# A change to a kernel

A Trainium2 kernel in raw Bass. Each change is traced through the code before it is run; then its result is given, and at the end why.

## The inputs

From the reference program:

~~~python
kernel_name = 'mk_gnn_resnorm_d2_gnn_r32_d7d7f8'
~~~

The reference program's inputs, by name, type and shape:

~~~text
x: float32 [3125, 256]
src: int32 [50000]
dst: int32 [50000]
L0_gnn_W0: float32 [256, 512]
L0_gnn_b0: float32 [256]
L0_gnn_W1: float32 [256, 512]
L0_gnn_b1: float32 [256]
L1_gnn_W_self: float32 [256, 256]
L1_gnn_W_neigh: float32 [256, 256]
~~~

## The kernel

This version passes the check below. Parts that the changes do not touch are left out, as marked.

~~~python
from contextlib import ExitStack
import concourse.bass as bass
from concourse import mybir
N, E, F = 3125, 50000, 256
P = 125
NT = N // P
CH = E // P
PARTS = ((0, 112), (112, P))
BOTH = 16 * len(PARTS)
SLAB = N + 3
G = 4
W = 25
WT = P // W
NW = N // W
QW = 5
QKEY = NT * QW
QN = N // QW
QJ = 2
QS = P
SETS = [(0, 7), (7, 13), (13, 19), (19, 25)]
FILLS = len(SETS)
EW = 5 * P
EWP = EW + 3
XC = [0, 7, 13, 19, 25]
PICKS = [(0, 125), (125, QN)]
OWN = {1: [0], 2: [1], 3: [2, 3]}
OWN.update((_t, [_t]) for _t in range(4, NT))
PACK = 128
KEEP = 4
KEY = NT * W
B0W = 13
EQ, EG = 4, CH // 4
YS = 2.0 ** 10
NSC = 8
NST = 16
PC = P + 1
REG = NT * PC
HELD = 8
CR = 6
ZG = 5
MAXK = 32
TINY = 2.0 ** -16
EPS = 1e-5
NEG = -3.0e38
ROUND = 12582912.0
TG = [4, 8, 5, 8]
TG0 = [0, 4, 12, 17]
DG = [(0, 9), (9, 17), (17, 25)]
F32, F16, I32, U16 = mybir.dt.float32, mybir.dt.float16, mybir.dt.int32, mybir.dt.uint16
ALU = mybir.AluOpType
ACT = mybir.ActivationFunctionType
X = mybir.AxisListType.X
ds = bass.ds
def gnn(nc, x, src, dst, w0, b0, w1, b1, wself, wneigh, out):
    ctx = ExitStack()
    with ctx:
        sem_names = set()
        def sem(name):
            assert name not in sem_names
            sem_names.add(name)
            return ctx.enter_context(nc.semaphore(name))
        class Arena:
            def __init__(self, at, end):
                self.at, self.end = (at + 31) // 32 * 32, end
            def __call__(self, name, shape, dt):
                size = 2 if dt in (F16, U16) else 4
                for n in shape[1:]:
                    size *= n
                t = nc.alloc_sbuf_tensor_at(name, shape, dt, offset=self.at)
                self.at += (size + 31) // 32 * 32
                assert self.at <= self.end, (name, self.at, self.end)
                return t
# ... lines 73 to 104 left out
        own = bld("own", [P, 2, 2 * F], F32)
# ... lines 106 to 108 left out
        iota16 = bld("iota16", [P, KEY], F16)
        woff = bld("woff", [P, NW], F32)
# ... lines 111 to 127 left out
        warm = held[5]("warm", [128, 640], F16)
# ... lines 129 to 144 left out
        before = pre("before", [EG, EQ, QN], F16)
# ... lines 146 to 160 left out
        inc_f = pre("inc_f", [P, CH], F32)
        rev_f = pre("rev_f", [P, CH], F32)
        wcol = pre("wcol", [P, 1], F32)
# ... lines 164 to 197 left out
        c_dram = nc.dram_tensor("c_dram", (NT, P, N), F16).ap()
        wparts_dram = nc.dram_tensor("wparts_dram", (2, 128, 8 * F), F16).ap()
        own_dram = nc.dram_tensor("own_dram", (NT, P, F), F32).ap()
        own1_dram = nc.dram_tensor("own1_dram", (NT, P, F), F32).ap()
        z_dram = nc.dram_tensor("z_dram", (NT, P, F), F32).ap()
        x_t = x.rearrange("(t p) f -> t p f", p=P)
        out_t = out.rearrange("(t p) f -> t p f", p=P)
        pair = [ctx.enter_context(nc.psum_tensor(f"pair{i}", [128, 8, 128], F32)) for i in range(2)]
        both = [t[:, :, :].rearrange("p (b w) c -> p b (w c)", b=2) for t in pair]
        bank = [pair[i // 2][:, 4 * (i % 2):4 * (i % 2) + 4, :].rearrange("p w c -> p (w c)") for i in range(4)]
        bank += [ctx.enter_context(nc.psum_tensor(f"bank{i}", [128, 512], F32)) for i in range(4, 8)]
        tr16 = [bank[4 + i][:, :].bitcast(F16).rearrange("p (k c) -> p k c", c=128) for i in range(2)]
        xp = bank[7][:, 0:2 * P].rearrange("p (c n) -> p c n", c=2)
        agg, dense = bank[0:3], bank[3:5]
        out3 = [bank[i] for i in (7, 2, 0, 1, 5, 6, 3, 4)]
        const_ready = sem("const_ready")
        src_loaded, dst_loaded, dst_more = sem("src_loaded"), sem("dst_loaded"), sem("dst_more")
        floats_ready, pieces_in, pieces_ready = sem("floats_ready"), sem("pieces_in"), sem("pieces_ready")
        x_loaded, w_loaded, wn_loaded, b_loaded = [sem(f"x_loaded{i}") for i in range(4)], sem("w_loaded"), sem("wn_loaded"), sem("b_loaded")
        warm_ready, edge_keys, win_lims, lims_rows = sem("warm_ready"), sem("edge_keys"), sem("win_lims"), sem("lims_rows")
        keys_t, lims_b, rows_t = sem("keys_t"), sem("lims_b"), sem("rows_t")
        diag_ready = sem("diag_ready")
        wt_psum, wt_copied = sem("wt_psum"), sem("wt_copied")
        stat_ready, stat_psum, stat_red, stat_row = sem("stat_ready"), sem("stat_psum"), sem("stat_red"), sem("stat_row")
        scale_row, scale_psum, scale_ready = sem("scale_row"), sem("scale_psum"), sem("scale_ready")
        table_ready, w_sums = sem("table_ready"), sem("w_sums")
        before_ready, firsts_b, pick_ready, picked = sem("before_ready"), sem("firsts_b"), sem("pick_ready"), sem("picked")
        firsts_copied = sem("firsts_copied")
        row_copied, cols_ready, cols_copied = sem("row_copied"), sem("cols_ready"), sem("cols_copied")
        squared = sem("squared")
        count_ready, counted, matched_ready = sem("count_ready"), sem("counted"), sem("matched_ready")
        slow_step, win_rows, bound_step = sem("slow_step"), sem("win_rows"), sem("bound_step")
        unscale_ready, tree_step = sem("unscale_ready"), sem("tree_step")
        win_hot, win_done, win_read = sem("win_hot"), sem("win_done"), sem("win_read")
# ... lines 232 to 234 left out
        win_free, tr_done, tr_free = sem("win_free"), sem("tr_done"), [sem("tr_free0"), sem("tr_free1")]
# ... lines 236 to 257 left out
        def halves(i):
            if i < 2:
                out = w_parts[0][:, i].rearrange("p q (a f) -> p q a f", a=2)
                return out[:, 0], out[:, 1], w_t[1][:, i::2, :], scales[:, 4:5]
            at = (i - 2) * F
            out = w_parts[1][:, :, :, at:at + F]
            return out[:, :, 0, :], out[:, :, 1, :], (ws_nat, wn_nat)[i - 2][:, :, :], scales[:, 3 + i:4 + i]
        def home(T):
            return (T + 1) % NT
        block = ctx.enter_context(nc.Block())
        @block.sync
        def _(sp):
            def load_edges(j, e, first, more):
                by_row = e.rearrange("(p c) -> p c", c=EQ * P)
                sp.dma_start(edges_i[:, j, 0:EQ * P], by_row).then_inc(first, 16)
                sp.dma_start(edges_i[0:EG - 1, j, EQ * P:EW], by_row[1:EG, 0:P]).then_inc(more, 16)
                sp.dma_start(edges_i[EG - 1:EG, j, EQ * P:EW], by_row[0:1, 0:P]).then_inc(more, 16)
# ... lines 275 to 278 left out
            def load_x_piece(c):
                for lo, hi in PARTS:
                    sp.dma_start(xs32[lo:hi, XC[c]:XC[c + 1], :], x.rearrange("(t p) f -> p t f", p=P)[lo:hi, XC[c]:XC[c + 1]]
                                 ).then_inc(x_loaded[c], 16)
# ... lines 283 to 290 left out
            def store_slab(t):
                sp.wait_ge(slab_ready, t + 1)
                for lo, hi in PARTS:
                    sp.dma_start(c_dram[t, lo:hi, :], slab[t % 2][lo:hi, 0:N]).then_inc(slab_stored[t % 2], 16)
            def store_own(t):
                if t:
                    sp.wait_ge(own_copied, t + 2)
                else:
                    sp.wait_ge(own_scaled, 1)
                sp.dma_start(own_dram[t], own[:, t % 2, 0:F]).then_inc(own_stored[t % 2], 16)
            for t in range(NT - 1):
                if t == 2:
# ... lines 303 to 316 left out
            def load_w(l):
                sp.dma_start(w_lay[:, :, :, :].rearrange("p h q f -> p (h q f)"), wparts_dram[l]).then_inc(w_in[l], 16)
            def load_bias(l, b):
                sp.dma_start(bias_sb[:, :], b.rearrange("(o f) -> o f", o=1).broadcast_to([P, F])
                             ).then_inc(bias_loaded[l], 16)
            def load_own(l, T):
                k = l * NT + T
                if k > 1:
                    sp.wait_ge(t2_ready, k - 1)
                if l:
                    sp.wait_ge(own1_stored, 16 * T + 16)
                else:
                    sp.wait_ge(own_stored[T % 2], 16 * (T // 2 + 2))
                sp.dma_start(own_in[k % 2][:, :], (own_dram, own1_dram)[l][T]).then_inc(own_loaded[k % 2], 16)
            def turn(i):
                sp.wait_ge(y_ready if i >= NT else lo_ready, i % NT + 1)
                if i > 1:
                    sp.wait_ge(mm_done, i - 1)
                sp.dma_start_transpose(tr_sb[i % 2][:, :, :], part[i % 2][:, :]).then_inc(turned[i % 2], 16)
            def store_own1(T):
                sp.wait_ge(own1_copied, T + 1)
                sp.dma_start(own1_dram[T], own_st[:, :]).then_inc(own1_stored, 16)
# ... lines 339 to 352 left out
            def load_x(T):
                if T > 1:
                    sp.wait_ge(x_read, T - 1)
                sp.dma_start(x_in[T % 2][:, :], x_t[T]).then_inc(x_in_loaded[T % 2], 16)
            def load_c(T):
                if T >= CR:
                    sp.wait_ge(c_loaded[T % CR], BOTH * (T // CR))
                for lo, hi in PARTS:
                    sp.dma_start(region[home(T)][lo:hi, 0:N], c_dram[T, lo:hi, :]).then_inc(c_loaded[T % CR], 16)
            def store_z(T):
                sp.wait_ge(z_copied, T + 1)
                sp.dma_start(z_dram[T], z_st[T % 2][:, :]).then_inc(z_stored[T % 2], 16)
# ... lines 365 to 391 left out
            def load_z(g):
                sp.dma_start(zt[:, g * ZG:(g + 1) * ZG, :], z_dram[g * ZG:(g + 1) * ZG].rearrange("t p f -> p t f")
                             ).then_inc(z_loaded[g], 16)
# ... lines 395 to 404 left out
        def _(pool):
            nc.gpsimd.iota(win_row[:, :], [[1, QN]], base=0, channel_multiplier=0,
                           allow_small_or_imprecise_dtypes=True).then_inc(win_rows, 1)
            nc.gpsimd.memset(ones_h[:, :], 1.0).then_inc(win_rows, 1)
            nc.gpsimd.iota(chunk_no[:, :], [[1, EQ]], base=0, channel_multiplier=EQ,
                           allow_small_or_imprecise_dtypes=True).then_inc(const_ready, 1)
            nc.gpsimd.iota(minus_row[:, :], [[-1, QN]], base=0, channel_multiplier=0,
                           allow_small_or_imprecise_dtypes=True).then_inc(const_ready, 1)
            nc.gpsimd.memset(ones_row[:, :], 1.0).then_inc(const_ready, 1)
            nc.gpsimd.memset(quint[:, EW:EWP], 0.0).then_inc(const_ready, 1)
            nc.gpsimd.memset(piece[:, :, EW:EWP], 0.0).then_inc(const_ready, 1)
            nc.gpsimd.memset(shift128[:, :], float(PACK)).then_inc(const_ready, 1)
            nc.gpsimd.memset(identf[:, :], 0.0).then_inc(pool_step, 1)
            nc.gpsimd.memset(ident16[:, :], 0.0).then_inc(pool_step, 1)
            pool.wait_ge(pool_step, 2)
            nc.gpsimd.memset(identx[:, :], 0.0).then_inc(pool_step, 1)
            pool.wait_ge(pool_step, 3)
            for m, n in ((identf, 128), (ident16, PC), (identx, P)):
                nc.gpsimd.affine_select(out=m[:, :], in_=m[:, :], compare_op=ALU.not_equal, fill=1.0, base=0,
                                        pattern=[[-1, n]], channel_multiplier=1).then_inc(const_ready, 1)
            nc.gpsimd.memset(stat[:, :], 0.0).then_inc(const_ready, 1)
            nc.gpsimd.iota(iota128[:, :], [[1, 128]], base=0, channel_multiplier=0,
                           allow_small_or_imprecise_dtypes=True).then_inc(const_ready, 1)
            nc.gpsimd.memset(ones16[:, :], 1.0).then_inc(const_ready, 1)
            nc.gpsimd.memset(epsy[:, :], EPS / YS ** 2).then_inc(const_ready, 1)
            nc.gpsimd.memset(epsb[:, :], EPS).then_inc(const_ready, 1)
            for i in range(2):
                nc.gpsimd.memset(slab[i][:, N:SLAB], 0.0).then_inc(const_ready, 1)
            nc.gpsimd.memset(onesf[:, :], 1.0).then_inc(const_ready, 1)
            nc.gpsimd.memset(onesq[:, :], 1.0).then_inc(const_ready, 1)
            nc.gpsimd.iota(iota16[:, :], [[1, KEY]], base=0, channel_multiplier=0,
                           allow_small_or_imprecise_dtypes=True).then_inc(const_ready, 1)
            nc.gpsimd.iota(woff[:, :], [[KEY, NW]], base=0, channel_multiplier=0,
                           allow_small_or_imprecise_dtypes=True).then_inc(const_ready, 1)
            nc.gpsimd.iota(inc_f[:, :], [[1, EQ], [EQ, EG]], base=1, channel_multiplier=0,
                           allow_small_or_imprecise_dtypes=True).then_inc(const_ready, 1)
            nc.gpsimd.iota(rev_f[:, :], [[-1, EQ], [-EQ, EG]], base=CH, channel_multiplier=0,
                           allow_small_or_imprecise_dtypes=True).then_inc(const_ready, 1)
            nc.gpsimd.iota(wcol[:, :], [[0, 1]], base=0, channel_multiplier=1,
                           allow_small_or_imprecise_dtypes=True).then_inc(const_ready, 1)
            pool.wait_ge(const_ready, 9)
            pool.wait_ge(ws_loaded, 16)
            for c in range(2):
                w_eye = ws_nat[:, c, c * 128:(c + 1) * 128]
                nc.gpsimd.tensor_tensor(w_eye, w_eye, identf[:, :], ALU.add).then_inc(eye_added, 1)
            steps = [3]
            def step(ins):
                steps[0] += 1
                ins.then_inc(pool_step, 1)
                pool.wait_ge(pool_step, steps[0])
            def split_a0(t):
                pool.wait_ge(own_copied, t + 2)
                if t == 0:
                    pool.wait_ge(scale_ready, 1)
                    nc.gpsimd.tensor_tensor(own[:, 0, :], own[:, 0, :], scales[0:P, 1:2].broadcast_to([P, 2 * F]), ALU.mult
                                            ).then_inc(own_scaled, 1)
                    pool.wait_ge(own_scaled, 1)
                a0 = own[:, t % 2, F:2 * F]
                nc.gpsimd.tensor_copy(xs[:, t, 0:F], a0).then_inc(a0_hi, 1)
                pool.wait_ge(a0_hi, t + 1)
                nc.gpsimd.tensor_tensor(xs[:, t, F:2 * F], a0, xs[:, t, 0:F], ALU.subtract).then_inc(a0_split, 1)
            pool.sem_inc(a0_split, 2)
            for t in range(NT):
                split_a0(t)
            def add_bias(k):
                pool.wait_ge(own_loaded[k % 2], 16 * (k // 2 + 1))
                nc.gpsimd.tensor_tensor(own_in[k % 2][:, :], own_in[k % 2][:, :], bias_sb[:, :], ALU.add).then_inc(own_biased, 1)
            for done in tr_free:
                pool.wait_ge(done, 2 * NT + 1)
            pool.wait_ge(a0_split, NT + 2)
            for i, t in enumerate(part):
                nc.gpsimd.memset(t[96:128, :], 0.0).then_inc(part_zeroed, 1)
                pool.wait_ge(part_zeroed, i + 1)
            pool.wait_ge(bias_loaded[0], 16)
            nc.gpsimd.tensor_tensor(bias_sb[:, :], bias_sb[:, :], scales[0:P, 1:2].broadcast_to([P, F]), ALU.mult
                                    ).then_inc(bias_scaled, 1)
            pool.wait_ge(bias_scaled, 1)
            for T in range(NT):
                add_bias(T)
            def y_low(T):
                pool.wait_ge(y_high, T + 1)
                out = part[(NT + T) % 2][0:P, :]
                nc.gpsimd.tensor_tensor(out[:, F:2 * F], t2[(NT + T) % 2][:, :], out[:, 0:F], ALU.subtract).then_inc(y_ready, 1)
            def sp_low(T):
                pool.wait_ge(sp_high, T + 1)
                nc.gpsimd.tensor_tensor(xs[:, T, F:2 * F], work[T % 2][:, :], xs[:, T, 0:F], ALU.subtract).then_inc(sp_ready, 1)
            pool.wait_ge(bias_loaded[1], 16)
            add_bias(NT)
            for T in range(NT):
                if T + 1 < NT:
                    add_bias(NT + T + 1)
                y_low(T)
                if T > 2:
                    sp_low(T - 3)
            for T in range(NT - 3, NT):
                sp_low(T)
        NCONST = 23
        @block.vector
        def _(dve):
            done = [0]
            def step(ins):
                done[0] += 1
                ins.then_inc(dve_step, 1)
                dve.wait_ge(dve_step, done[0])
            v = nc.vector
            def whole_part(out, given, size, step):
                step(v.tensor_scalar(out, given, 1.0 / size, 0.5 / size - 0.5, ALU.mult, ALU.add))
                step(v.tensor_scalar(out, out, ROUND, -ROUND, ALU.add, ALU.add))
            def noted(ins):
                done[0] += 1
                ins.then_inc(dve_step, 1)
                return done[0]
            v.memset(warm[:, :], 1.0).then_inc(warm_ready, 1)
            dve.wait_ge(dst_loaded, 16)
            step(v.tensor_copy(ends[:, 0, :], edges_i[:, 1, P - 1:EQ * P:P]))
# ... lines 520 to 533 left out
            dve.wait_ge(firsts_copied, 2)
            dve.wait_ge(const_ready, 1)
            for g in range(EQ):
                v.tensor_scalar(pick[:, g, :], firsts[:, :], chunk_no[:, g:g + 1], None, ALU.is_equal).then_inc(pick_ready, 1)
            def unpack(k):
                lo, hi = PICKS[k]
                dve.wait_ge(row_copied, k + 1)
                step(v.scalar_tensor_tensor(held_row[:, :, lo:hi], row[:, :, lo:hi], float(PACK * PACK - PACK), row[:, :, lo:hi],
                                            ALU.is_lt, ALU.mult))
                step(v.tensor_tensor(fold[:, lo:hi], held_row[:, 0, lo:hi], held_row[:, 1, lo:hi], ALU.add))
                step(v.tensor_scalar(row_key[:, lo:hi], fold[:, lo:hi], 1.0 / PACK, -0.49, ALU.mult, ALU.add))
                v.tensor_scalar(row_key[:, lo:hi], row_key[:, lo:hi], ROUND, -ROUND, ALU.add, ALU.add).then_inc(cols_ready, 1)
                dve.wait_ge(cols_ready, 2 * k + 1)
                v.scalar_tensor_tensor(row_src[:, lo:hi], row_key[:, lo:hi], -float(PACK), fold[:, lo:hi],
                                       ALU.mult, ALU.add).then_inc(cols_ready, 1)
            def count(k):
                lo, hi = PICKS[k]
                step(v.tensor_scalar(row_hit[:, lo:hi], row_key[:, lo:hi], 1.0, None, ALU.min))
                v.tensor_reduce(hits[:, k:k + 1], row_hit[:, lo:hi], X, ALU.add).then_inc(count_ready, 1)
            def quick_hots(t, k):
                lo, hi = SETS[k]
                n = 2 * (hi - lo)
                if t:
                    dve.wait_ge(win_done, FILLS * (t - 1) + k + 1)
                iota = iota128[:, :].rearrange("p (o a d) -> p o a d", o=1, d=2).broadcast_to([QS, n, 64, 2])
                job = jobs[:, NT * t + lo:NT * t + hi].rearrange("p w g (o d) -> p (w g) o d", o=1).broadcast_to([QS, n, 64, 2])
                v.tensor_tensor(hots[k][:, :, :, :].rearrange("p w g (a d) -> p (w g) a d", d=2), iota, job, ALU.is_equal
                                ).then_inc(win_hot, 1)
            def clear_tr():
                for m in (bank[4], bank[5]):
                    v.memset(m[:, :].rearrange("p (k c) -> p k c", c=64)[:, :, P // 2:64], 0.0).then_inc(tr_cleared, 1)
            dve.wait_ge(w_loaded, 32)
            dve.wait_ge(const_ready, 10)
            def sum_w(l, h):
                at = 6 + 2 * l + h
                v.tensor_reduce(stat[:, at:at + 1], w_nat[:, l, h, :], X, ALU.add, apply_absolute_value=True).then_inc(w_sums, 1)
            def largest_wn():
                dve.wait_ge(wn_loaded, 16)
                v.tensor_reduce(stat[:, 12:14], wn_nat[:, :, :], X, ALU.max, apply_absolute_value=True
                                ).then_inc(stat_ready, 1)
            def largest_ws():
                dve.wait_ge(b_loaded, 16)
                v.tensor_reduce(stat[:, 14:16], bcol[:, :].rearrange("p (h o) -> p h o", o=1), X, ALU.max,
                                apply_absolute_value=True).then_inc(stat_ready, 1)
                dve.wait_ge(eye_added, 2)
                v.tensor_reduce(stat[:, 10:12], ws_nat[:, :, :], X, ALU.max, apply_absolute_value=True
                                ).then_inc(stat_ready, 1)
            sum_w(0, 0)
            sum_w(0, 1)
            sum_w(1, 0)
            unpack(0)
            dve.wait_ge(const_ready, NCONST)
            dve.wait_ge(cols_copied, 2)
            quick_hots(0, 0)
            quick_hots(0, 1)
            clear_tr()
            dve.wait_ge(cols_ready, 2)
            count(0)
            quick_hots(0, 2)
            quick_hots(0, 3)
            sum_w(1, 1)
            largest_wn()
            unpack(1)
            dve.wait_ge(cols_ready, 4)
            count(1)
            quick_hots(1, 0)
            quick_hots(1, 1)
            dve.wait_ge(counted, 1)
            v.tensor_copy(matched[:, :], bank[5][0:1, 0:1]).then_inc(matched_ready, 1)
            quick_hots(1, 2)
            quick_hots(1, 3)
            largest_ws()
            def general_table():
                count = [0]
                def step(ins):
                    count[0] += 1
                    ins.then_inc(slow_step, 1)
                    dve.wait_ge(slow_step, count[0])
                dve.wait_ge(win_hot, 2 * FILLS)
                dve.wait_ge(win_done, FILLS)
                by_chunk = [edges_f[:, j, 0:EQ * P].rearrange("p (g q) -> p g q", g=EQ) for j in range(2)]
                whole_part(hi_f[:, 1], by_chunk[1], W, step)
                whole_part(hi_f[:, 0], by_chunk[0], P, step)
                step(v.scalar_tensor_tensor(key[:, :, :], hi_f[:, 1], float(NT * W - W), by_chunk[1], ALU.mult, ALU.add))
                step(v.scalar_tensor_tensor(srcp[:, :, :], hi_f[:, 0], -float(P), by_chunk[0], ALU.mult, ALU.add))
                step(v.scalar_tensor_tensor(key[:, :, :], hi_f[:, 0], float(W), key[:, :, :], ALU.mult, ALU.add))
                v.engine_nop().then_inc(edge_keys, 2)
                step(v.tensor_reduce(wlim[:, 1, :], hi_f[:, 1], X, ALU.max))
                step(v.tensor_reduce(wlim[:, 0, :], hi_f[:, 1], X, ALU.min))
                for j in range(2):
                    for g in range(EQ):
                        last = v.tensor_scalar(wdiag[:, j, g, :], identf[0:EG, 0:EG], wlim[:, j, g:g + 1], None, ALU.mult)
                last.then_inc(diag_ready, 1)
                dve.wait_ge(keys_t, 1)
                step(v.memset(key_t[:, CH:CH + G], -1.0))
                step(v.memset(srcp_t[:, CH:CH + G], 0.0))
                for out, b in ((srcp_t, bank[0]), (key_t, bank[1])):
# ... lines 631 to 651 left out
            def bound_rows():
                dve.wait_ge(stat_psum, 1)
                v.tensor_reduce(stat_r[:, 0:1], bank[6][0:NST, 0:128], X, ALU.max).then_inc(stat_red, 1)
                v.tensor_reduce(stat_r[:, 1:2], bank[6][0:NST, 0:128], X, ALU.add).then_inc(stat_red, 1)
            def bounds():
                count = [0]
                def step(ins):
                    count[0] += 1
                    ins.then_inc(bound_step, 1)
                    dve.wait_ge(bound_step, count[0])
# ... lines 662 to 677 left out
            def scales_out():
                dve.wait_ge(scale_psum, 1)
                v.tensor_copy(scales[:, :], bank[6][:, 32:32 + 2 * NSC]).then_inc(scale_ready, 1)
                dve.wait_ge(scale_ready, 1)
                v.tensor_tensor(unscale[:, 0:2], scales[:, NSC:NSC + 2], scales[:, NSC + 3:NSC + 5], ALU.mult
                                ).then_inc(unscale_ready, 1)
                v.tensor_scalar(unscale[:, 2:4], scales[:, NSC + 5:NSC + 7], 1.0 / YS, None, ALU.mult
                                ).then_inc(unscale_ready, 1)
                dve.wait_ge(unscale_ready, 2)
                v.tensor_tensor(unscale[:, 4:6], unscale[:, 0:2], scales[:, 1:NSC:6], ALU.mult).then_inc(unscale_ready, 1)
                v.tensor_tensor(unscale[:, 6:7], unscale[:, 3:4], scales[:, 2:3], ALU.mult).then_inc(unscale_ready, 1)
            def w_low(i):
                dve.wait_ge(w_hi, i + 1)
                hi, lo, w, by = halves(i)
                v.scalar_tensor_tensor(lo, w, by, hi, ALU.mult, ALU.subtract).then_inc(w_split, 1)
            def tr_copy(t, g):
                dve.wait_ge(tr_done, 4 * t + g + 1)
                v.tensor_copy(ct[:, TG0[g]:TG0[g] + TG[g], t, :], tr16[1][0:P, 0:TG[g], 0:PC]).then_inc(tr_free[1], 1)
# ... lines 696 to 711 left out
                def step(ins):
                    count[0] += 1
                    ins.then_inc(tree_step, 1)
                    dve.wait_ge(tree_step, count[0])
# ... lines 716 to 725 left out
                v.tensor_tensor(deg16[T % 2][:, 1, :], tree2[:, 0:PC], deg16[T % 2][:, 0, :], ALU.subtract).then_inc(deg_split, 1)
            def first_trees():
                for free in tr_free:
                    dve.wait_ge(free, 2 * NT + 1)
                sum_tree(0)
                sum_tree(1)
            dve.wait_ge(matched_ready, 1)
            total = dve.value_load(matched[0:1, 0:1], min_val=0, max_val=E)
            with dve.If(total > E - 1):
                for t in range(1, NT):
                    more = t + 1 < NT
                    if more:
                        quick_hots(t + 1, 0)
                    if t == 1:
                        bound_rows()
                    if t == 2:
                        dve.wait_ge(cols_copied, 4)
                    tr_copy(t - 1, 1)
                    if more:
                        quick_hots(t + 1, 1)
                    if t == 2:
                        scales_out()
                    if 3 < t < 6:
                        w_low(2 * t - 8)
                    if more:
                        quick_hots(t + 1, 2)
                    if t == 1:
                        bounds()
                    if more:
                        quick_hots(t + 1, 3)
                    tr_copy(t - 1, 3)
# ... lines 757 to 777 left out
            def invert(T):
                dve.wait_ge(deg_done, T + 1)
                step(v.tensor_scalar(rdeg[0][:, T:T + 1], bank[7][0:P, T:T + 1], 1.0, None, ALU.max))
                step(v.reciprocal(rdeg[0][:, T:T + 1], rdeg[0][:, T:T + 1]))
                v.tensor_scalar(rdeg[1][:, T:T + 1], rdeg[0][:, T:T + 1], scales[0:P, NSC + 7:NSC + 8], None, ALU.mult
                                ).then_inc(deg_ready, 1)
            def first_half(l, T):
                k = l * NT + T
                dve.wait_ge(own_biased, k + 1)
                dve.wait_ge(deg_ready, T + 1)
                dve.wait_ge(agg_done, k + 1)
                return noted(v.scalar_tensor_tensor(t2[k % 2][:, :], agg[k % 3][0:P, 0:F], rdeg[l][:, T:T + 1],
                                                      own_in[k % 2][:, :], ALU.mult, ALU.add))
            def second_half(l, T):
                k = l * NT + T
                v.scalar_tensor_tensor(t2[k % 2][:, :], agg[k % 3][0:P, F:2 * F], rdeg[l][:, T:T + 1], t2[k % 2][:, :],
                                       ALU.mult, ALU.add).then_inc(t2_ready, 1)
            def a1_low(T):
                dve.wait_ge(a1_hi, T + 1)
                v.scalar_tensor_tensor(a1[:, T, F:2 * F], dense[T % 2][0:P, F:2 * F], unscale[0:P, 5:6], a1[:, T, 0:F],
                                       ALU.mult, ALU.subtract).then_inc(a1_lo, 1)
# ... lines 799 to 817 left out
            def largest(T, r):
                b = T % 2
                if r == 0:
                    dve.wait_ge(hn_ready, T + 1)
                    if T > 1:
                        dve.wait_ge(sp_ready, T - 1)
                else:
                    dve.wait_ge(dve_step, replaced[T])
                found[T] = noted(v.max(m8[b][:, :], (work if r else hn)[b][:, :]))
            def replace(T, r):
                b = T % 2
                dve.wait_ge(dve_step, found[T])
                replaced[T] = noted(v.match_replace(work[b][:, :], m8[b][:, :], (work if r else hn)[b][:, :], NEG))
            def keep_largest(T):
                b = T % 2
                dve.wait_ge(dve_step, replaced[T])
                v.scalar_tensor_tensor(work[b][:, :], work[b][:, :], NEG, hn[b][:, :], ALU.is_equal, ALU.mult
                                       ).then_inc(sparse_ready, 1)
# ... lines 836 to 880 left out
                dve.wait_ge(n3_read, T + 1)
                step(v.bn_stats(st6[b][:, :], z))
                v.bn_aggr(mv[b][:, :], st6[b][:, :]).then_inc(var3, 1)
                dve.wait_ge(sd3, T + 1)
                step(v.reciprocal(sd[b][:, 1:2], sd[b][:, 0:1]))
                v.tensor_scalar(z, z, mv[b][:, 0:1], sd[b][:, 1:2], ALU.subtract, ALU.mult).then_inc(o_ready, 1)
        @block.scalar
        def _(act):
            a = nc.scalar
            act.sem_inc(win_free, 2)
            for free in tr_free:
                act.sem_inc(free, 1)
            act.sem_inc(own_copied, 1)
            for i in range(2):
                act.sem_inc(own_stored[i], 16)
            def as_float(j, n):
                a.activation(edges_f[:, j], edges_i[:, j], ACT.Copy).then_inc(floats_ready, 1)
                act.wait_ge(floats_ready, n)
            act.wait_ge(dst_loaded, 16)
            act.wait_ge(dst_more, 32)
            as_float(1, 1)
            act.wait_ge(src_loaded, 48)
            as_float(0, 2)
            act.wait_ge(firsts_b, 2)
            a.activation(firsts[:, 0:4 * P], bank[0][0:EG, 0:4 * P], ACT.Copy).then_inc(firsts_copied, 1)
            a.activation(firsts[:, 4 * P:QN], bank[1][0:EG, 0:P], ACT.Copy).then_inc(firsts_copied, 1)
            act.wait_ge(pieces_in, 2)
            a.activation(piece[:, 1, 0:EW], row_no[:, :], ACT.Copy, scale=1.0 / PACK ** 2).then_inc(pieces_ready, 1)
            act.wait_ge(pieces_in, 3)
            a.activation(piece[:, 0, 0:EW], slot_no[:, :], ACT.Copy, scale=1.0 / PACK).then_inc(pieces_ready, 1)
            def weights_out(l, h):
                act.wait_ge(wt_psum, 2 * l + h + 1)
                b = bank[6 + h]
                a.activation(w_t[l][:, :, h * 128:(h + 1) * 128],
                             b[:, :].rearrange("p (c o) -> p c o", c=4), ACT.Copy).then_inc(wt_copied, 1)
            def slots_out(k):
                lo, hi = PICKS[k]
                act.wait_ge(picked, k + 1)
                given = both[1][0:P, :, 0:hi - lo] if k else bank[4][0:P, 0:2 * hi].rearrange("p (b w) -> p b w", b=2)
                a.activation(row[:, :, lo:hi], given,
                             ACT.Relu, bias=shift128[:, :], scale=float(PACK ** 2)).then_inc(row_copied, 1)
            def jobs_out(k):
                lo, hi = PICKS[k]
                for g, m in ((1, row_key), (0, row_src)):
                    act.wait_ge(cols_ready, 2 * k + 2 - g)
                    a.activation(jobs[:, lo:hi, g, :], m[:, lo:hi].rearrange("p (w o) -> p w o", o=1).broadcast_to([QS, hi - lo, 2]),
                                 ACT.Copy).then_inc(cols_copied, 1)
            def square_x(c):
                act.wait_ge(x_loaded[c], BOTH)
                if c:
                    act.wait_ge(squared, c)
                n = (XC[c + 1] - XC[c]) * F
                a.activation(x_junk[:, 0:n], xs32[:, XC[c]:XC[c + 1], :].rearrange("p t f -> p (t f)"), ACT.Square, scale=TINY,
                             accum_out=stat[0:P, c:c + 1]).then_inc(squared, 1)
            def quick_copy(t, f):
                act.wait_ge(win_done, FILLS * t + f + 1)
                if f == 0 and t > 1:
                    act.wait_ge(slab_stored[t % 2], BOTH * (t // 2))
                lo, hi = SETS[f]
                n = hi - lo
                a.activation(slab3[t % 2][:, :, lo * QW:hi * QW].rearrange("p b (w d) -> p b w d", d=QW),
                             pair[f % 2][0:P, 0:n, 0:QKEY].rearrange("p w (b d) -> p b w d", d=QW),
                             ACT.Copy).then_inc(slab_ready if f == FILLS - 1 else win_read, 1)
            weights_out(0, 0)
            weights_out(0, 1)
            slots_out(0)
            act.wait_ge(const_ready, 10)
            square_x(0)
            jobs_out(0)
# ... lines 950 to 958 left out
            def win_copy(t, par, u):
# ... lines 960 to 968 left out
                a.activation(out1, bank[2 * q + 1][0:P, 0:(NT - B0W) * W].rearrange("p (b d) -> p b d", d=W),
                             ACT.Copy).then_inc(win_free, 1)
                if u == WT - 1:
                    act.wait_ge(win_free, w + 3)
                    act.sem_inc(slab_ready, 1)
            def tr_copy(t, g):
                act.wait_ge(tr_done, 4 * t + g + 1)
                a.activation(ct[:, TG0[g]:TG0[g] + TG[g], ds(t, 1), :].rearrange("p b o s -> p (b o) s"),
                             tr16[g % 2][0:P, 0:TG[g], 0:PC], ACT.Copy).then_inc(tr_free[g % 2], 1)
            def own_t(t):
                act.wait_ge(own_tp, t + 1)
                a.activation(x_t32[:, :, :], xp, ACT.Copy).then_inc(own_tcopied, 1)
            def own_first():
                act.wait_ge(own_done, 1)
                a.activation(own[:, 0, :], bank[6][0:P, :], ACT.Copy).then_inc(own_copied, 1)
            def own_copy(t, par, m):
                act.wait_ge(own_done, t + 1)
                act.wait_ge(scale_ready, 1)
                act.wait_ge(own_stored[par], 16 * m + 16)
                act.wait_ge(a0_split, t + 1)
                a.activation(own[:, par, :], bank[6][0:P, :], ACT.Copy, scale=scales[0:P, 1:2]).then_inc(own_copied, 1)
            def w_high(i):
                act.wait_ge(eye_added, 2)
                hi, _, w, by = halves(i)
                a.activation(hi, w, ACT.Copy, scale=by).then_inc(w_hi, 1)
            def quick_copies():
                quick_copy(0, FILLS - 1)
                square_x(3)
                for t in range(1, NT):
                    own = OWN[t]
                    quick_copy(t, 0)
                    if t == 1:
                        own_t(0)
                    tr_copy(t - 1, 0)
                    quick_copy(t, 1)
                    if t > 2:
                        own_copy(own[0], own[0] % 2, own[0] // 2)
                        if t + 1 < NT:
                            own_t(own[0] + 1)
                    if 3 < t < 6:
                        w_high(2 * t - 8)
                    quick_copy(t, 2)
                    tr_copy(t - 1, 2)
                    if 3 < t < 6:
                        w_high(2 * t - 7)
                    if t == HELD:
                        act.wait_ge(w_stored, 32)
                    quick_copy(t, 3)
                    if t == 1:
# ... lines 1018 to 1030 left out
                def two_tiles(m, own0):
                    t = m * 2 + 1
                    for par, tt, own_out in ((1, t, own0), (0, t + 1, own_copy)):
                        for u in range(WT):
                            win_copy(tt, par, u)
                            if u < 4:
                                tr_copy(tt - 1, u)
                            if u == 1:
                                own_t(tt - 1)
                            if u == 4:
                                own_out(tt - 1, 1 - par, m)
# ... lines 1042 to 1053 left out
            with act.If(total < E):
                square_x(3)
                act.wait_ge(win_read, FILLS - 1)
                act.wait_ge(table_ready, 1)
                copies()
                own_t(NT - 1)
                own_copy(NT - 1, 0, NT // 2)
            def part_free(i):
                if i > 1:
                    act.wait_ge(turned[i % 2], 16 * (i // 2))
            def h_high(T):
                act.wait_ge(t2_ready, T + 1)
                part_free(T)
                a.activation(part[T % 2][0:P, 0:F], t2[T % 2][:, :], ACT.Relu).then_inc(hi_ready, 1)
            def own1_out(T):
                act.wait_ge(mm_done, T + 1)
                if T:
                    act.wait_ge(own1_stored, 16 * T)
                ps = dense[T % 2]
                a.activation(own_st[:, :], ps[0:P, 0:F], ACT.Copy, scale=unscale[0:P, 1:2]).then_inc(own1_copied, 1)
                a.activation(a1[:, T, 0:F], ps[0:P, F:2 * F], ACT.Copy, scale=unscale[0:P, 5:6]).then_inc(a1_hi, 1)
            def degree(T, k):
                lo, hi = DG[k]
                if T or k:
                    act.wait_ge(deg_summed, len(DG) * T + k)
                a.activation(unread[:, 0:(hi - lo) * P].rearrange("p (b s) -> p b s", s=P), ct[:, lo:hi, T, 0:P], ACT.Copy, accum_out=deg_part[:, T, k:k + 1]).then_inc(deg_summed, 1)
            act.wait_ge(slab_stored[0], BOTH * 13)
            act.wait_ge(slab_stored[1], BOTH * 12)
# ... lines 1082 to 1105 left out
            def dense_out(T):
                act.wait_ge(mm_done, NT + T + 1)
                ps = dense[(NT + T) % 2]
                if T > 1:
                    act.wait_ge(sparse_ready, T - 1)
                a.activation(hn[T % 2][:, :], ps[0:P, F:2 * F], ACT.Copy, scale=unscale[0:P, 6:7]).then_inc(hn_ready, 1)
                if T > 1:
                    act.wait_ge(z_stored[T % 2], 16 * (T // 2))
                a.activation(z_st[T % 2][:, :], ps[0:P, 0:F], ACT.Copy, scale=unscale[0:P, 2:3]).then_inc(z_copied, 1)
            def root(T):
                act.wait_ge(var_ready, T + 1)
                a.activation(sd[T % 2][:, 0:1], mv[T % 2][:, 1:2], ACT.Sqrt, bias=epsy[:, :], scale=1.0 / YS ** 2
                             ).then_inc(sd_ready, 1)
            def y_high_part(T):
                act.wait_ge(normed, T + 1)
                part_free(NT + T)
                a.activation(part[(NT + T) % 2][0:P, 0:F], t2[(NT + T) % 2][:, :], ACT.Copy).then_inc(y_high, 1)
            def sp_high_part(T):
                act.wait_ge(sparse_ready, T + 1)
                a.activation(xs[:, T, 0:F], work[T % 2][:, :], ACT.Copy).then_inc(sp_high, 1)
            for T in range(NT):
                if T > 1:
# ... lines 1128 to 1141 left out
        def _(pe):
            mm = nc.tensor.matmul
            def keep_clock(b, n):
                for _i in range(n):
                    mm(b[:, :], warm[:, 0:128], warm[:, 128:640], start=True, stop=True, skip_group_check=True)
            pe.wait_ge(warm_ready, 1)
            keep_clock(bank[3], 14)
            for g in range(EQ):
# ... lines 1150 to 1155 left out
            def weights_t(l, h):
                for c in range(4):
                    last = nc.tensor.transpose(bank[6 + h][:, c * 128:(c + 1) * 128],
                                               w_nat[:, l, h, c * 128:(c + 1) * 128], identf[:, :])
                last.then_inc(wt_psum, 1)
            keep_clock(bank[3], 8)
            pe.wait_ge(w_loaded, 32)
            pe.wait_ge(const_ready, 7)
            weights_t(0, 0)
            weights_t(0, 1)
            pe.wait_ge(firsts_copied, 2)
            pe.wait_ge(const_ready, 5)
            keep_clock(bank[3], 4)
            for k, (lo, hi) in enumerate(PICKS):
# ... lines 1170 to 1185 left out
            def fill(t, f):
                n = FILLS * t + f
                pe.wait_ge(win_hot, n + 1)
                if n == 1:
                    pe.wait_ge(row_copied, 2)
                if n >= 2:
# ... lines 1192 to 1194 left out
                    else:
                        pe.wait_ge(win_read, (FILLS - 1) * t2 + f2 + 1)
                for u in range(SETS[f][1] - SETS[f][0]):
                    last = mm(pair[f % 2][:, u, 0:QKEY], hots[f][:, u, 0, :], hots[f][:, u, 1, 1:QKEY + 1], start=True, stop=True,
# ... lines 1199 to 1207 left out
            pe.wait_ge(count_ready, 2)
            pe.wait_ge(const_ready, NCONST)
            for k in range(2):
                last = mm(bank[5][0:1, 0:1], hits[:, k:k + 1], onesq[:, 0:1], start=k == 0, stop=k == 1)
# ... lines 1212 to 1228 left out
            def bounds_t():
                pe.wait_ge(squared, 4)
                pe.wait_ge(stat_ready, 3)
                pe.wait_ge(w_sums, 4)
                pe.wait_ge(wt_copied, 4)
                nc.tensor.transpose(bank[6][0:NST, 0:128], stat[:, :], identf[:, :]).then_inc(stat_psum, 1)
            def bounds_row():
                pe.wait_ge(stat_red, 2)
                mm(bank[6][0:1, 0:NST], stat_r[:, 0:1], identf[0:NST, 0:NST], start=True, stop=True)
                mm(bank[6][0:1, NST:2 * NST], stat_r[:, 1:2], identf[0:NST, 0:NST], start=True, stop=True).then_inc(stat_row, 1)
            def scales_b():
                pe.wait_ge(scale_row, 1)
                mm(bank[6][:, 32:32 + 2 * NSC], onesf[:, :], srow[:, :], start=True, stop=True).then_inc(scale_psum, 1)
            pe.wait_ge(matched_ready, 1)
            pe.sem_inc(jobs_done, G)
            def job(q, k, start, stop):
                pe_kw = dict(start=start, stop=stop, skip_group_check=True)
                mm(bank[2 * q][0:P, 0:B0W * W], src_hot[k][:, 0:P], key_hot[k][:, 0:B0W * W], **pe_kw)
                mm(bank[2 * q + 1][0:P, 0:(NT - B0W) * W], src_hot[k][:, 0:P], key_hot[k][:, B0W * W:KEY], **pe_kw
                   ).then_inc(jobs_done, 1)
# ... lines 1249 to 1262 left out
            def transposes(t, par, g):
                pe.wait_ge(slab_ready, t + 1)
                pe.wait_ge(tr_free[g % 2], 2 * t + g // 2 + 1)
                for i in range(TG[g]):
                    last = nc.tensor.transpose(tr16[g % 2][:, i, 0:P],
                                               slab[par][:, (TG0[g] + i) * P:(TG0[g] + i) * P + 128], ident16[:, 0:P])
                last.then_inc(tr_done, 1)
            def in_parts(out, lhs, w, halves=(0, 1)):
                for h in halves:
                    for k, (pt, q) in enumerate(((0, 0), (0, 1), (1, 0))):
                        last = mm(out, lhs(2 * pt + h), w[:, h, q, :], start=h == 0 and k == 0, stop=h == 1 and k == 2,
                                  skip_group_check=True)
                return last
            def own_transposes(t, rows_):
                for h in range(2):
                    last = nc.tensor.transpose(xp[:, h, :], rows_[:, h * 128:(h + 1) * 128], identx[:, :])
                last.then_inc(own_tp, 1)
            def next_transposes(t):
                if t in XC:
                    pe.wait_ge(x_loaded[XC.index(t)], BOTH)
                own_transposes(t, xs32[:, t, :])
            def own_staged_transposes(t):
                pe.wait_ge(own_staged, t + 1)
                own_transposes(t, xstage)
            def own_product(t, h):
                if h == 0:
                    pe.wait_ge(own_tcopied, t + 1)
                    pe.wait_ge(own_copied, t + 1)
                last = mm(bank[6][0:P, :].rearrange("p (a f) -> p a f", a=2), x_t32[:, h, :], w0_t[:, h::2, :], start=h == 0, stop=h == 1,
                          skip_group_check=True)
                if h == 1:
                    last.then_inc(own_done, 1)
# ... lines 1295 to 1350 left out
            def block_of(T, t):
                return region[T][:, t * PC:t * PC + (128 if t < NT - 1 else P)]
            def aggregate(l, T, t0, t1):
                k = l * NT + T
                if t0 == 0 and k > 2:
                    pe.wait_ge(t2_ready, k - 2)
                for t in range(t0, t1):
                    lhs = block_of(T, t)
                    ins = mm(agg[k % 3][0:lhs.shape[1], :], lhs, parts[l][:, t, :], start=t == 0, stop=t == NT - 1,
                             skip_group_check=True)
                if t1 == NT:
                    ins.then_inc(agg_done, 1)
            def product(i):
                pe.wait_ge(turned[i % 2], 16 * (i // 2 + 1))
                if 1 < i < NT + 2:
                    pe.wait_ge(a1_lo, i - 1)
                elif i > 1:
                    pe.wait_ge(z_copied, i - NT - 1)
                    pe.wait_ge(hn_ready, i - NT - 1)
                pe.wait_ge(w_in[i // NT], 16)
                in_parts(dense[i % 2][:, :], lambda k: tr_sb[i % 2][:, k, :], w_lay).then_inc(mm_done, 1)
            def degrees(T):
                pe.wait_ge(deg_split, T + 1)
                if T:
                    pe.wait_ge(deg_ready, T)
                mm(bank[7][0:P, T:T + 1], deg16[T % 2][:, 0, 0:P], ones16[:, :], start=True, stop=False, skip_group_check=True)
                mm(bank[7][0:P, T:T + 1], deg16[T % 2][:, 1, 0:P], ones16[:, :], start=False, stop=True, skip_group_check=True
                   ).then_inc(deg_done, 1)
# ... lines 1379 to 1396 left out
            with pe.If(total < E):
                pe.wait_ge(win_read, FILLS - 1)
                general_table()
                bounds_t()
# ... lines 1401 to 1438 left out
            def last_sum(T, b0_, b1_):
                if b0_ == 0:
                    pe.wait_ge(c_loaded[T % CR], BOTH * (T // CR + 1))
                    if T >= 8:
                        pe.wait_ge(n3_read, T - 7)
                for b in range(b0_, b1_):
                    lhs = region[home(T)][:, b * P:b * P + (128 if b < NT - 1 else P)]
                    ins = mm(out3[T % 8][0:lhs.shape[1], :], lhs, xs[:, b, :], start=b == 0, stop=b == NT - 1,
                             skip_group_check=True)
                if b1_ == NT:
                    ins.then_inc(n3_done, 1)
# ... lines 1450 to 1473 left out
_INS = ["x", "src", "dst", "L0_gnn_W0", "L0_gnn_b0", "L0_gnn_W1", "L0_gnn_b1", "L1_gnn_W_self", "L1_gnn_W_neigh"]
def kernel(**inputs):
# ... lines 1476 to 1481 left out
    for name in _INS:
        a = _np.ascontiguousarray(inputs[name])
        arrays[f"in_{name}_dram"] = a
        args.append(nc.dram_tensor(f"in_{name}_dram", a.shape, _mybir.dt.from_np(a.dtype), kind="ExternalInput").ap())
    out = nc.dram_tensor("out_dram", (N, F), _mybir.dt.float32, kind="ExternalOutput").ap()
# ... lines 1487 to 1490 left out
~~~

## The check

Each version is built for the chip and then run in the instruction-level simulator with its race detector on. The run must end, and the outputs must be finite and agree with the reference within bounds. A version can fail by a data race, a semaphore race, a deadlock, NaN or inf, wrong values, a read of memory that it has not written, or a refusal by the build. The simulator fills memory that was never written with NaN and refuses most reads of bytes that still belong to an earlier tile.

## Change 1, to the kernel above

~~~diff
--- before.py
+++ after.py
@@ -210,7 +210,7 @@
         xp = bank[7][:, 0:2 * P].rearrange("p (c n) -> p c n", c=2)
         agg, dense = bank[0:3], bank[3:5]
         out3 = [bank[i] for i in (7, 2, 0, 1, 5, 6, 3, 4)]
-        const_ready = sem("const_ready")
+        const_ready, general_ready = sem("const_ready"), sem("general_ready")
         src_loaded, dst_loaded, dst_more = sem("src_loaded"), sem("dst_loaded"), sem("dst_more")
         floats_ready, pieces_in, pieces_ready = sem("floats_ready"), sem("pieces_in"), sem("pieces_ready")
         x_loaded, w_loaded, wn_loaded, b_loaded = [sem(f"x_loaded{i}") for i in range(4)], sem("w_loaded"), sem("wn_loaded"), sem("b_loaded")
@@ -425,6 +425,7 @@
             nc.gpsimd.memset(stat[:, :], 0.0).then_inc(const_ready, 1)
             nc.gpsimd.iota(iota128[:, :], [[1, 128]], base=0, channel_multiplier=0,
                            allow_small_or_imprecise_dtypes=True).then_inc(const_ready, 1)
+            pool.wait_ge(cols_ready, 2)
             nc.gpsimd.memset(ones16[:, :], 1.0).then_inc(const_ready, 1)
             nc.gpsimd.memset(epsy[:, :], EPS / YS ** 2).then_inc(const_ready, 1)
             nc.gpsimd.memset(epsb[:, :], EPS).then_inc(const_ready, 1)
@@ -432,21 +433,21 @@
                 nc.gpsimd.memset(slab[i][:, N:SLAB], 0.0).then_inc(const_ready, 1)
             nc.gpsimd.memset(onesf[:, :], 1.0).then_inc(const_ready, 1)
             nc.gpsimd.memset(onesq[:, :], 1.0).then_inc(const_ready, 1)
-            nc.gpsimd.iota(iota16[:, :], [[1, KEY]], base=0, channel_multiplier=0,
-                           allow_small_or_imprecise_dtypes=True).then_inc(const_ready, 1)
-            nc.gpsimd.iota(woff[:, :], [[KEY, NW]], base=0, channel_multiplier=0,
-                           allow_small_or_imprecise_dtypes=True).then_inc(const_ready, 1)
-            nc.gpsimd.iota(inc_f[:, :], [[1, EQ], [EQ, EG]], base=1, channel_multiplier=0,
-                           allow_small_or_imprecise_dtypes=True).then_inc(const_ready, 1)
-            nc.gpsimd.iota(rev_f[:, :], [[-1, EQ], [-EQ, EG]], base=CH, channel_multiplier=0,
-                           allow_small_or_imprecise_dtypes=True).then_inc(const_ready, 1)
-            nc.gpsimd.iota(wcol[:, :], [[0, 1]], base=0, channel_multiplier=1,
-                           allow_small_or_imprecise_dtypes=True).then_inc(const_ready, 1)
-            pool.wait_ge(const_ready, 9)
             pool.wait_ge(ws_loaded, 16)
             for c in range(2):
                 w_eye = ws_nat[:, c, c * 128:(c + 1) * 128]
                 nc.gpsimd.tensor_tensor(w_eye, w_eye, identf[:, :], ALU.add).then_inc(eye_added, 1)
+            pool.wait_ge(win_hot, 2 * FILLS)
+            nc.gpsimd.iota(wcol[:, :], [[0, 1]], base=0, channel_multiplier=1,
+                           allow_small_or_imprecise_dtypes=True).then_inc(general_ready, 1)
+            nc.gpsimd.iota(iota16[:, :], [[1, KEY]], base=0, channel_multiplier=0,
+                           allow_small_or_imprecise_dtypes=True).then_inc(general_ready, 1)
+            nc.gpsimd.iota(woff[:, :], [[KEY, NW]], base=0, channel_multiplier=0,
+                           allow_small_or_imprecise_dtypes=True).then_inc(general_ready, 1)
+            nc.gpsimd.iota(inc_f[:, :], [[1, EQ], [EQ, EG]], base=1, channel_multiplier=0,
+                           allow_small_or_imprecise_dtypes=True).then_inc(general_ready, 1)
+            nc.gpsimd.iota(rev_f[:, :], [[-1, EQ], [-EQ, EG]], base=CH, channel_multiplier=0,
+                           allow_small_or_imprecise_dtypes=True).then_inc(general_ready, 1)
             steps = [3]
             def step(ins):
                 steps[0] += 1
@@ -498,7 +499,7 @@
                     sp_low(T - 3)
             for T in range(NT - 3, NT):
                 sp_low(T)
-        NCONST = 23
+        NCONST = 18
         @block.vector
         def _(dve):
             done = [0]
@@ -582,7 +583,7 @@
             sum_w(0, 1)
             sum_w(1, 0)
             unpack(0)
-            dve.wait_ge(const_ready, NCONST)
+            dve.wait_ge(const_ready, 11)
             dve.wait_ge(cols_copied, 2)
             quick_hots(0, 0)
             quick_hots(0, 1)
@@ -610,6 +611,7 @@
                     ins.then_inc(slow_step, 1)
                     dve.wait_ge(slow_step, count[0])
                 dve.wait_ge(win_hot, 2 * FILLS)
+                dve.wait_ge(general_ready, 5)
                 dve.wait_ge(win_done, FILLS)
                 by_chunk = [edges_f[:, j, 0:EQ * P].rearrange("p (g q) -> p g q", g=EQ) for j in range(2)]
                 whole_part(hi_f[:, 1], by_chunk[1], W, step)
@@ -738,6 +740,7 @@
                         quick_hots(t + 1, 0)
                     if t == 1:
                         bound_rows()
+                        dve.wait_ge(general_ready, 5)
                     if t == 2:
                         dve.wait_ge(cols_copied, 4)
                     tr_copy(t - 1, 1)
@@ -893,6 +896,8 @@
             act.sem_inc(own_copied, 1)
             for i in range(2):
                 act.sem_inc(own_stored[i], 16)
+            act.wait_ge(warm_ready, 1)
+            a.activation(own[0:1, 0, 0:1], warm[0:1, 0:1], ACT.Copy)
             def as_float(j, n):
                 a.activation(edges_f[:, j], edges_i[:, j], ACT.Copy).then_inc(floats_ready, 1)
                 act.wait_ge(floats_ready, n)
@@ -999,6 +1004,7 @@
                     quick_copy(t, 0)
                     if t == 1:
                         own_t(0)
+                        act.wait_ge(general_ready, 5)
                     tr_copy(t - 1, 0)
                     quick_copy(t, 1)
                     if t > 2:
~~~

### Trace

1. Inventory, in diff order.
 - The new semaphore `general_ready` is declared.
 - Pool: `wait_ge(cols_ready, 2)` goes in before the `ones16` memset.
 - Pool: five iotas (`iota16`, `woff`, `inc_f`, `rev_f`, `wcol`) and `wait_ge(const_ready, 9)` leave their place.
 - Pool: after the `w_eye` adds come `wait_ge(win_hot, 2 * FILLS)` and the five iotas, now incrementing `general_ready`.
 - `NCONST` goes from 23 to 18.
 - DVE: the wait before `quick_hots(0, 0)` goes from `NCONST` to 11.
 - DVE: waits on `general_ready` 5 are added in `general_table` and in the quick loop at t == 1.
 - ACT: a wait on `warm_ready` and a one-element Copy from `warm` to `own`.
 - ACT: a wait on `general_ready` 5 at t == 1 of `quick_copies`.

2. Does 18 match the increments? In Pool order: `chunk_no` 1, `minus_row` 2, `ones_row` 3, `quint` 4, `piece` 5, `shift128` 6, three `affine_select` 7 to 9, `stat` 10, `iota128` 11, `ones16` 12, `epsy` 13, `epsb` 14, two slab pads 15 and 16, `onesf` 17, `onesq` 18. The five removed ones were 19 to 23. The total is 18, so PE's `pe.wait_ge(const_ready, NCONST)` can be met and means every remaining constant. `general_ready` gets exactly five increments against waits of 5.

3. Can Pool's `pool.wait_ge(cols_ready, 2)` hang? `cols_ready` 2 comes from DVE's `unpack(0)`. Before that, DVE needs `const_ready` 10, which Pool's increments 1 to 11 supply before its new wait. `unpack(0)` needs `row_copied` 1 from `slots_out(0)`, which needs `picked` from PE. PE's printed `const_ready` waits on the way are 7 and 5. The pick lines (1170 to 1185) are left out, and no printed `const_ready` wait above 11 lies on this path. ACT's `const_ready` 10 comes after `slots_out(0)` and is also below 11. No cycle is visible.

4. Can the wait on `win_hot` 8 hang? The eight increments are `quick_hots(0, 0..3)` and `quick_hots(1, 0..3)`.
 - The first four need `const_ready` 11 and `cols_copied` 2, both independent of later Pool work.
 - `quick_hots(1, k)` needs `win_done` k + 1 from PE.
 - Before `quick_hots(1, 2)`, DVE waits `counted` 1, which needs PE past `const_ready` 18 and `count_ready` 2. Pool reaches 18 before both the `ws_loaded` wait and the `win_hot` wait.
 - `largest_ws` needs `eye_added` 2. It follows `quick_hots(1, 3)`, and the adds precede Pool's `win_hot` wait.
 
 So Pool gets past 8, which is reached before the branch and holds on either side of it. All increments of `win_hot` come from DVE's `quick_hots`, in that engine's order, and the later ones only raise the value, so the threshold stays unambiguous.

5. What did the removed `wait_ge(const_ready, 9)` protect? The `w_eye` add reads `identf`, written by an `affine_select` on the same engine. The Trainium skill's GPSIMD reference says consecutive Pool instructions are no barrier between the cores, so reliance on queue order would be a poor closure. The new chain carries it instead: DVE executes `dve.wait_ge(const_ready, 10)` before `unpack(0)`, and Pool waits for `unpack(0)` through `cols_ready` 2. Count 10 lies past the three selects at 7 to 9. The read remains ordered.

6. DVE's wait of 11: which constants does DVE touch between it and the branch? `quick_hots` reads `iota128` (number 11) and `jobs`, the latter under `cols_copied`. `clear_tr` writes PSUM. `count` uses immediates. `unpack` reads `row`. `hits` is read by PE with `onesq`, under 18. In `general_table`, `identf` is 7. Nothing printed needs 12 to 18 at this point.

7. Who reads 12 to 18 afterwards? PE's `hits` by `onesq` product follows `NCONST`. `counted`, then `matched_ready`, follow from it, so everything past the branch on the engines that wait for `matched_ready` is after 18. `onesf` in `scales_b` and `ones16` in `degrees` are later on PE. The slab pads are read by `transposes`, also later on PE. `epsy` in ACT's `root` hangs on `var_ready`, far downstream of PE products. The pads and the ACT copies into `0:N` are different bytes. All have an ordering line.

8. The late iotas: who reads them? `iota16`, `woff`, `inc_f`, `rev_f` and `wcol` have no printed reader; the general-path bodies are partly left out. DVE's `general_table` waits `general_ready` 5 before `edge_keys` and `diag_ready` are raised, so consumers chained through DVE are covered.

9. Who overwrites their bytes? `inc_f`, `rev_f` and `wcol` belong to `pre`, which later tensors may share. Question: could a quick-path write land before or while Pool writes late?
 - DVE waits `general_ready` 5 at t == 1 before `tr_copy(0, 1)`; before it come `quick_hots(2, 0)` and `bound_rows`, writing `hots` and `stat_r`.
 - ACT waits before `tr_copy(0, 0)`. Before it in the t == 1 pass come `quick_copy(1, 0)` into slab and `own_t(0)` into `x_t32`. Slab was already written for t = 0. The placement of `x_t32` is left out, so overlap there cannot be shown.
 - Pool's own `xs` writes follow `scale_ready`, raised by `scales_out` at t == 2, after DVE's wait.
 - SP's t == 2 block follows `store_slab(1)`, whose `slab_ready` 2 is raised by `quick_copy(1, 3)`, after ACT's wait.
 
 In the general branch ACT starts `copies` only after `table_ready`, which DVE raises in the general path behind its wait; the exact raising line is left out.

10. The ACT addition. `warm` is written by DVE's memset, which raises `warm_ready` to 1; ACT waits for it, so the read is of initialised bytes. F16 SBUF to F32 SBUF Copy on one partition is legal for ScalarE. The write hits `own[0, 0, 0]` and carries no increment. Is it ordered with `own_first`, which rewrites `own[:, 0, :]`? The next ACT instruction increments `floats_ready`, and ACT waits for that itself in `as_float`. The skill's PSUM page gives ScalarE's queue as strict FIFO, so that completion covers the tiny copy; every later ACT instruction follows it. Pool and SP readers of `own` wait on `own_copied` 2 or `own_scaled`, after `own_first`. `act.sem_inc(own_copied, 1)` preceding the copy releases nobody, since the lowest printed consumer wait is 2 for Pool and PE's wait of 1 in `own_product` also needs `own_tcopied`, which ACT raises later.

11. Weighing. Counts and the removed same-engine wait close on printed lines; on the deadlock paths no cycle is visible. The riskiest new access is the late Pool write of `inc_f`, `rev_f` and `wcol` against the quick path's reuse of that space; it closes at `dve.wait_ge(general_ready, 5)` and `act.wait_ge(general_ready, 5)` at t == 1. The residual doubt is unseen placement and unseen general-path lines. The forecast is a pass.

Verdict before the run: it passes the check (chance of passing: 86 in 100).

### Result

The version passed the check.

## Why change 1 passed

A near version failed with a data race:

~~~text
RaceCondition: Single-core race (core 0)
WRITE(ct_49) without proper synchronization with prior op WRITE(rev_f_138) which is Pool instruction #35, but this WRITE is only synchronized with Pool instructions through #30.
Prior Instruction I-980 :  PL Iota out=[dt.float32@rev_f_138_set:[[400, 125], [1, 400]]] pattern=[[-1, 4], [-4, 100]] base=400 channel_multiplier=0  update:S[general_ready]++1
Current Instruction I-5078 : ACT Activation wait:S[tr_done]>=3 out=[dt.float16@ct_49_set+37800:[[78750, 125], [3150, 5], [1, 126]]] in=[dt.float16@bank4_set:[[1024, 125], [128, 5], [1, 126]], 0, 1, 0] func=ActivationFunctionType.Copy  update:S[tr_free0]++1
~~~

From that version to this one:

~~~diff
--- before.py
+++ after.py
@@ -741,4 +741,5 @@
                     if t == 1:
                         bound_rows()
+                        dve.wait_ge(general_ready, 5)
                     if t == 2:
                         dve.wait_ge(cols_copied, 4)
@@ -1004,4 +1005,5 @@
                     if t == 1:
                         own_t(0)
+                        act.wait_ge(general_ready, 5)
                     tr_copy(t - 1, 0)
                     quick_copy(t, 1)
~~~

The weak place is `rev_f`, whose iota now runs late on Pool. The near version's message shows `ct` reusing those bytes: ACT's Copy writes `ct_49_set+37800` after waiting only for `tr_done` 3. That is `tr_copy(0, 2)`: 4·0+2+1 = 3, and 12·3150 = 37800. The racing partner is Pool #35, the iota incrementing `general_ready`, while ACT was ordered only through #30.

In the kernel before change 1 this iota counted towards `const_ready` 23, and both DVE (before `quick_hots(0, 0)`) and PE waited for `NCONST`, so the order reached the first `tr_done`. With `NCONST` 18 that path is gone.

`act.wait_ge(general_ready, 5)` at t == 1 stands before `tr_copy(t - 1, 0)`, so ACT's first `ct` write, and on that queue the group at 37800, follows all five iotas. `dve.wait_ge(general_ready, 5)` does the same before DVE's `tr_copy(0, 1)`; no message names a DVE pair, so its need is not shown.

The deciding rule comes from the message: a write to reused bytes needs a synchronised path from the earlier write by another engine. The code supplies it. The simulator pass settles nothing about the chip.

The trace in hindsight. The forecast was right. Step 9 decided it: it asked about late iota bytes and closed on the two `general_ready` waits, without naming `ct` as the victim. One inference in step 9 is weak: "Slab was already written for t = 0" speaks of `slab3[0]`, whereas `quick_copy(1, 0)` writes `slab3[1]`. It also rested on left-out lines for the placement of `x_t32` and SP's t == 2 block, and step 8 for the general-path readers. The counts of 18 and 5 recount correctly. The pass shows no reported race from those placements on the path that ran; the general branch for other inputs stays not run if the inputs took the quick one.

To carry over. When a constant's write is moved later, onto a new semaphore, check each engine that later reuses those bytes: the old count's wait may have ordered those writes too, even where nobody reads the constant.
